# A change to a kernel

A Trainium2 kernel in raw Bass. Each change is traced through the code before it is run; then its result is given, and at the end why.

## The inputs

The reference program's inputs, by name, type and shape:

~~~text
x: float32 [16, 112, 256]
ctx_768: float32 [16, 375, 192]
g_xattn: float32 [2]
g_ffn: float32 [2]
L0_xattn_Wq: float32 [256, 256]
L0_xattn_bq: float32 [256]
L0_xattn_Wk: float32 [192, 256]
L0_xattn_bk: float32 [256]
L0_xattn_Wv: float32 [192, 256]
L0_xattn_bv: float32 [256]
L0_xattn_Wo: float32 [256, 256]
L0_xattn_bo: float32 [256]
L0_ffn_gate_w: float32 [256, 8]
L0_ffn_ew1: float32 [8, 256, 512]
L0_ffn_ew2: float32 [8, 256, 512]
L0_ffn_ew3: float32 [8, 512, 256]
L0_ffn_sw1: float32 [256, 512]
L0_ffn_sw2: float32 [256, 512]
L0_ffn_sw3: float32 [512, 256]
L1_xattn_w_q: float32 [256, 1024]
L1_xattn_w_k: float32 [192, 1024]
L1_xattn_w_v: float32 [192, 1024]
L1_xattn_w_o: float32 [1024, 256]
L1_xattn_b_o: float32 [256]
L1_ffn_W_router: float32 [8, 256]
L1_ffn_b_router: float32 [8]
L1_ffn_experts_inter: float32 [8, 256, 1024]
L1_ffn_experts_out: float32 [8, 1024, 256]
~~~

## The kernel

This version passes the check below. Parts that the changes do not touch are left out, as marked.

~~~python
from contextlib import ExitStack
import concourse.bass as bass
from concourse import mybir
F32 = mybir.dt.float32
F32R = mybir.dt.float32r
I32 = mybir.dt.int32
BF16 = mybir.dt.bfloat16
ALU = mybir.AluOpType
ACT = mybir.ActivationFunctionType
AX = mybir.AxisListType
NB = 16
NQ = 112
D = 256
# ... lines 14 to 17 left out
NC = NK // KC
H = 16
EPS = 1e-5
S_AHEAD, MAX_AHEAD, EXP_AHEAD = 3, 3, 2
HALF = (slice(0, 64), slice(64, 128))
# ... lines 23 to 28 left out
class AttnShape:
    def __init__(self, tag, dh, bias):
        self.tag, self.dh, self.bias = tag, dh, bias
        self.inner = H * dh
        self.mt = self.inner // 128
        self.hpt = H // self.mt
        self.scale = float(dh) ** -0.5
        self.hph = self.hpt // 2
        self.group = 4 if dh == 16 else 2
        self.vw = 128 // self.group
        self.ngroups = H // self.group
        self.turn = 5
        self.late_norm = dh == 16
# ... lines 42 to 44 left out
        self.vparts = 1 if dh == 16 else 2
        self.vwide = self.inner // self.vparts
        self.vheads = H // self.vparts
        self.p_banks = 1 if dh == 16 else 2
        v = [[("v", part, c) for c in range(NC)] for part in range(self.vparts)]
        if dh == 16:
# ... lines 51 to 57 left out
        self.next_out, self.this_out = self.split_steps({s + 1: ps for s, ps in at.items()})
        self.order = [p for s in sorted(at) for p in at[s]]
        self.before = [p for s in sorted(self.next_at) for p in self.next_at[s]]
# ... lines 61 to 64 left out
        self.scalar_only = "n" if dh == 16 else "nv"
# ... lines 66 to 69 left out
    def split_steps(at):
        assert max(at) - H < min(at)
        return {s: ps for s, ps in at.items() if s < H}, {s - H: ps for s, ps in at.items() if s >= H}
# ... lines 73 to 76 left out
    def high(self, t, p):
# ... lines 78 to 82 left out
def walk(eng, turn, step):
    for h in range(turn):
        step(0, h, False, True)
    with eng.Fori(0, NB - 1) as i:
        for h in range(turn, H):
            step(i, h, True, True)
        for h in range(turn):
            step(i + 1, h, True, True)
    for h in range(turn, H):
        step(NB - 1, h, True, False)
# ... lines 93 to 99 stand in the diff
        return ctx.enter_context(nc.sbuf_tensor(f"{T}_{name}", shape, dt))
    def sem(name):
        return keep.enter_context(nc.semaphore(f"{T}_{name}"))
    wq_h, wq_l = sb("wq_h", [128, 2, A.inner], F32R), sb("wq_l", [128, 2, A.inner], F32R)
    wk_h, wk_l = sb("wk_h", [128, 2, A.inner], F32R), sb("wk_l", [128, 2, A.inner], F32R)
    wv_h, wv_l = sb("wv_h", [128, 2, A.inner], F32R), sb("wv_l", [128, 2, A.inner], F32R)
    wo = sb("wo", [128, A.ngroups, D])
# ... lines 107 to 112 left out
    v_sb = sb("v_sb", [128, NC, H, A.vw])
# ... lines 114 to 123 left out
    stats, mv = sb("stats", [128, NB, 6]), sb("mv", [128, NB, 2])
    var, rstd, tmp = sb("var", [128, NB]), sb("rstd", [128, NB]), sb("tmp", [128, NB])
    if A.bias:
# ... lines 127 to 130 left out
        spare = raw.rearrange("p k c n -> p k (c n)")
        inv_wide = spare[:, 0, 0:H * A.vw].rearrange("p (h w) -> p h w", h=H)
# ... lines 133 to 135 left out
    def pb(name):
        return ctx.enter_context(nc.psum_tensor(f"{T}_{name}", [128, 512], F32))
# ... lines 138 to 144 left out
    w_high = sem("w_high")
    w_split = sem("w_split")
    stats_done = sem("stats_done")
    dve_self = sem("dve_self")
    pool_waits = sem("pool_waits")
    std_done = sem("std_done")
    v_filled = sem("v_filled")
# ... lines 152 to 165 left out
    pT_done = sem("pT_done")
    pv_done = sem("pv_done")
    o_out = sem("o_out")
    sums_done = sem("sums_done")
    sums_out = sem("sums_out")
    proj_done = sem("proj_done")
    x_updated = sem("x_updated")
# ... lines 173 to 178 stand in the diff
        sp.dma_start(bo[:, :], dram["bo"]).then_inc(small_loaded, 16)
        sp.dma_start(wo[:, :, :], dram["wo"]).then_inc(small_loaded, 16)
        if A.bias:
            sp.dma_start(bq[:, :], dram["bq"]).then_inc(small_loaded, 16)
# ... lines 183 to 196 stand in the diff
    def _(pool):
        def await_(sem_, value):
            if not (isinstance(value, int) and value <= 0):
                pool.wait_ge(sem_, value)
                pool.sem_inc(pool_waits, 1)
        def split_context(b):
            await_(ctx_loaded, b * 16 + 16)
            await_(piece_done, b * A.np)
            nc.gpsimd.tensor_copy(ctx_h[:, :], ctx_raw[:, 0, :])
            nc.gpsimd.tensor_copy(ctx_b[:, :], ctx_raw[:, 1, :]).then_inc(ctx_high, 1)
            pool.wait_ge(ctx_high, b * 2 + 1)
            nc.gpsimd.tensor_tensor(ctx_l[:, :], ctx_raw[:, 0, :], ctx_h[:, :].bitcast(F32), ALU.subtract)\
                .then_inc(ctx_high, 1)
            pool.wait_ge(ctx_high, b * 2 + 2)
# ... lines 211 to 218 stand in the diff
                                 (q_l[:, :], qT_l[:, m, :, :])):
                last = nc.gpsimd.tensor_tensor(
                    masked, part[:, None, :].bitcast(F32).to_broadcast([128, A.hph, NQ]),
                    head_mask[:, :, :].to_broadcast([128, A.hph, NQ]), ALU.mult)
            last.then_inc(q_masked, 1)
        def double_q(t, m):
            await_(piece_out, A.out(t, ("q", m)))
            ms = slice(m * A.mq, (m + 1) * A.mq)
            for odd, mine in enumerate(HALF):
# ... lines 228 to 233 left out
        def step(b, h, prev, nxt):
            if h == A.split_at and nxt:
                split_context(b + 1)
            if nxt:
                for p in A.next_at.get(h, []):
                    if p[0] == "q":
                        prepare_q(b + 1, p[1])
# ... lines 241 to 254 stand in the diff
            if p[0] == "q" and A.bias:
                act.wait_ge(q_biased, t * 2 + p[1] + 1)
                wait(act, q_masked, t * 2 + p[1])
                for odd, mine in enumerate(HALF):
                    for rows in HALF:
                        last = nc.scalar.copy(q_h[rows, odd, :], q_t[mine, :])
# ... lines 261 to 265 left out
            elif p[0] == "v":
                nc.scalar.activation(v_sb[0:KC, p[2], p[1] * A.vheads:(p[1] + 1) * A.vheads, 0:A.dh],
                                     src[0:KC, 0:A.vwide].rearrange("p (h d) -> p h d", d=A.dh), ACT.Copy)\
# ... lines 269 to 272 left out
            elif p[0] == "q":
                ms = slice(p[1] * A.mq, (p[1] + 1) * A.mq)
                for odd, rows in enumerate(HALF):
                    last = nc.scalar.activation(q_twice[rows, ms, odd, 0, :],
                                                src[rows, 0:A.mq * NQ].rearrange("p (m q) -> p m q", q=NQ), ACT.Copy)
                last.then_inc(piece_high, 1)
            elif p[0] == "k":
                for odd, rows in enumerate(HALF):
                    if A.bias:
                        last = nc.scalar.activation(k_both[rows, p[1], odd, :], src[rows, 0:NKP], ACT.Identity,
                                                    bias=bk[rows, p[1]:p[1] + 1])
                    else:
                        last = nc.scalar.activation(k_both[rows, p[1], odd, :], src[rows, 0:NKP], ACT.Copy)
# ... lines 286 to 321 left out
        if A.late_norm:
            take_sums(NB - 1)
    @block.vector
    def _(dve):
        mine = [0]
        def link(ins):
# ... lines 328 to 353 stand in the diff
            nc.vector.tensor_scalar(xn[0:NQ, :], x_sb[0:NQ, bass.ds(b, 1), :].rearrange("p o d -> p (o d)"),
                                    mv[0:NQ, bass.ds(b, 1), 0], rstd[0:NQ, bass.ds(b, 1)],
                                    ALU.subtract, ALU.mult).then_inc(xn_done, 1)
        def piece_vector(t, p):
            if p not in A.late:
                return
            k = A.piece(p)
            src = p_ps[k % A.p_banks]
            if p[0] == "v":
                dve.wait_ge(piece_done, t * A.np + k + 1)
                out = v_sb[0:KC, p[2], p[1] * A.vheads:(p[1] + 1) * A.vheads, 0:A.dh]
                ins = src[0:KC, 0:A.vwide].rearrange("p (h d) -> p h d", d=A.dh)
                nc.vector.tensor_tensor(out, ins, bv[0:KC, :].rearrange("p (h d) -> p h d", d=A.dh),
                                        ALU.add).then_inc(piece_out, 1)
                return
            if p[0] == "q" and A.bias:
                m = p[1]
                dve.wait_ge(piece_done, t * A.np + k + 1)
                nc.vector.tensor_scalar(q_t[:, :], src[:, 0:NQ], bq[:, m:m + 1], A.scale, ALU.add, ALU.mult)\
                    .then_inc(q_biased, 1)
                dve.wait_ge(q_biased, t * 2 + m + 1)
                dve.wait_ge(piece_high, A.high(t, p))
                wait(dve, q_masked, t * 2 + m)
                for odd, rows in enumerate(HALF):
                    last = nc.vector.tensor_tensor(q_l[rows, :], q_t[rows, :], q_h[rows, odd, :].bitcast(F32),
                                                   ALU.subtract)
                last.then_inc(piece_out, 1)
                return
            dve.wait_ge(piece_high, A.high(t, p))
            if p[0] == "x":
                nc.vector.tensor_tensor(xT_l[:, p[1], :], src[:, 0:NQ], xT_h[:, p[1], :].bitcast(F32),
                                        ALU.subtract).then_inc(piece_out, 1)
            elif p[0] == "q":
                ms = slice(p[1] * A.mq, (p[1] + 1) * A.mq)
                for odd, rows in enumerate(HALF):
                    last = nc.vector.tensor_tensor(
                        qT_l[rows, ms, 0, :], src[rows, 0:A.mq * NQ].rearrange("p (m q) -> p m q", q=NQ),
                        q_twice[rows, ms, odd, 0, :].bitcast(F32), ALU.subtract)
                last.then_inc(piece_out, 1)
            else:
                for odd, rows in enumerate(HALF):
                    high, low = k_both[rows, p[1], odd, :].bitcast(F32), k_both[HALF[1 - odd], p[1], odd, :]
                    if A.bias:
                        last = nc.vector.scalar_tensor_tensor(
                            out=low, in0=src[rows, 0:NKP], scalar=bk[rows, p[1]:p[1] + 1], in1=high,
                            op0=ALU.add, op1=ALU.subtract)
                    else:
                        last = nc.vector.tensor_tensor(low, src[rows, 0:NKP], high, ALU.subtract)
# ... lines 402 to 406 left out
        def normalise(b, h):
# ... lines 408 to 410 left out
            nc.vector.reciprocal(rinv[0:NQ, h:h + 1], rsum[0:NQ, h:h + 1]).then_inc(inv_done, 1)
            dve.wait_ge(inv_done, b * H + h + 1)
            p = probs[0:NQ, h % P_RING, 0:NK]
            nc.vector.tensor_scalar(p, p, rinv[0:NQ, h:h + 1], None, ALU.mult).then_inc(normed, 1)
        def invert_sums(b, g):
# ... lines 416 to 419 left out
            nc.vector.reciprocal(rinv[0:NQ, heads], rsum[0:NQ, heads]).then_inc(inv_done, 1)
            dve.wait_ge(inv_done, 2 * (b * A.ngroups + g) + 1)
            nc.vector.tensor_copy(inv_wide[0:NQ, heads, :], rinv[0:NQ, heads, None].to_broadcast([NQ, A.group, A.vw]))\
                .then_inc(inv_done, 1)
        def take_output(b, half):
# ... lines 425 to 427 left out
            if A.late_norm:
                dve.wait_ge(sums_out, b + 1)
                nc.vector.tensor_tensor(out, ins, o_inv[:, :].rearrange("p (g q) -> p g q", q=NQ), ALU.mult)\
# ... lines 431 to 433 left out
        def update_x(b):
            dve.wait_ge(proj_done, b + 1)
            nc.vector.tensor_tensor(y_sb[0:NQ, :], y_ps[0:NQ, 0:D], bo[0:NQ, :], ALU.add).then_inc(x_updated, 1)
            dve.wait_ge(x_updated, 2 * b + 1)
            xb = x_sb[0:NQ, bass.ds(b, 1), :].rearrange("p o d -> p (o d)")
            nc.vector.scalar_tensor_tensor(out=xb, in0=y_sb[0:NQ, :], scalar=tg[0:NQ, tg_col:tg_col + 1],
                                           in1=xb, op0=ALU.mult, op1=ALU.add).then_inc(x_updated, 1)
# ... lines 441 to 473 left out
    @block.tensor
    def _(pe):
        def products(out, terms):
            for n, (a, b) in enumerate(terms):
                last = nc.tensor.matmul(out, a, b, start=(n == 0), stop=(n == len(terms) - 1))
            return last
        def await_taken(t, p):
            if p in A.late:
                pe.wait_ge(piece_out, A.out(t, p))
            else:
                pe.wait_ge(piece_high, A.high(t, p))
        def piece_tensor(t, p):
# ... lines 486 to 493 left out
            if p[0] == "x":
                pe.wait_ge(xn_done, t + 1)
                nc.tensor.transpose(dst[:, 0:NQ], xn[0:NQ, p[1] * 128:(p[1] + 1) * 128],
                                    ident[0:NQ, 0:NQ]).then_inc(piece_done, 1)
# ... lines 498 to 504 left out
            elif p[0] == "q" and not A.bias:
                pe.wait_ge(piece_high, A.high(t, ("n", p[1])))
                for n in range(A.mq):
                    cols = slice((p[1] * A.mq + n) * 128, (p[1] * A.mq + n + 1) * 128)
                    last = nc.tensor.transpose(dst[:, n * NQ:(n + 1) * NQ], q_rows[0:NQ, cols], ident[0:NQ, 0:NQ])
# ... lines 510 to 536 left out
        def score(b, h):
# ... lines 538 to 542 left out
            rows = HALF[half]
            terms = [(q_twice[:, m, half, v, :], k_both[:, m, half, :]), (qT_l[rows, m, v, :], k_both[rows, m, half, :])]
            products(s_ps[S_BANK[h]][0:NQ, 0:NKP], terms).then_inc(scores, 1)
        def flip(b, h):
            pe.wait_ge(exp_done if A.late_norm else normed, b * H + h + 1)
            wait(pe, pT_done, b * H + h + 1 - T_BANKS)
            for c in range(NC):
                last = nc.tensor.transpose(t_ps[h % T_BANKS][0:KC, c * NQ:(c + 1) * NQ],
                                           probs[0:NQ, h % P_RING, c * KC:(c + 1) * KC], ident[0:NQ, 0:NQ])
# ... lines 552 to 588 left out
        pe.wait_ge(w_split, 3)
# ... lines 590 to 622 left out
E_N = 8
# ... lines 624 to 631 left out
def routing(nc, keep, R, x_sb, ident, consts, dram, prefetch=None):
    ctx = ExitStack()
    T = R["tag"]
    def sb(name, shape, dt=F32):
        return ctx.enter_context(nc.sbuf_tensor(f"{T}_{name}", shape, dt))
    def sem(name):
        return keep.enter_context(nc.semaphore(f"{T}_{name}"))
# ... lines 639 to 642 left out
    stats, mv = sb("stats", [128, NB, 6]), sb("mv", [128, NB, 2])
    var, std, inv, tmp = (sb(n, [128, NB]) for n in ("var", "std", "inv", "tmp"))
    S3 = [128, NB, E_N]
    logit, shifted, ex, top0, top1, both, within, before, slots, picked = (
        sb(n, S3) for n in ("logit", "shifted", "ex", "top0", "top1", "both", "within", "before", "slots", "picked"))
# ... lines 648 to 660 left out
    loaded, stats_done, std_done = sem("loaded"), sem("stats_done"), sem("std_done")
# ... lines 662 to 666 left out
    block = ctx.enter_context(nc.Block())
    @block.sync
    def _(sp):
        sp.dma_start(gw[:, :, :], dram["gw"]).then_inc(loaded, 16)
        if prefetch is not None:
            prefetch(sp)
        if layer == 1:
            sp.dma_start(gb[:, :], dram["gb"]).then_inc(loaded, 16)
        else:
            shared = R["rows"][0:TOKENS, :].rearrange("(b p) d -> p b d", p=NQ)
            sp.wait_ge(xn_done, NB)
            sp.dma_start(shared, xn[0:NQ, :, :]).then_inc(copied, 16)
            sp.wait_ge(copied, 16)
    @block.scalar
    def _(act):
        act.wait_ge(stats_done, 1)
        nc.scalar.activation(std[0:NQ, :], var[0:NQ, :], ACT.Sqrt).then_inc(std_done, 1)
        for b in range(NB):
            act.wait_ge(flipped, b + 1)
            if b >= 2:
                act.wait_ge(gated, b - 1)
            nc.scalar.copy(xT[:, b % 2, :, :], t_ps[b % 2][:, :, 0:NQ]).then_inc(xT_out, 1)
        act.wait_ge(shifted_done, 1)
        nc.scalar.activation(ex[0:NQ, :, :], shifted[0:NQ, :, :], ACT.Exp).then_inc(exp_done, 1)
    @block.tensor
    def _(pe):
        def gate(b):
            pe.wait_ge(xT_out, b + 1)
            for c in range(2):
                last = nc.tensor.matmul(l_ps[0:NQ, b * E_N:(b + 1) * E_N], xT[:, b % 2, c, :], gw[:, c, :],
                                        start=(c == 0), stop=(c == 1))
            last.then_inc(gated, 1)
        pe.wait_ge(loaded, 16 * (1 + layer))
        for b in range(NB):
            pe.wait_ge(xn_done, b + 1)
            if b >= 2:
                pe.wait_ge(xT_out, b - 1)
            for c in range(2):
                last = nc.tensor.transpose(t_ps[b % 2][:, c, 0:NQ], xn[0:NQ, b, c * 128:(c + 1) * 128],
                                           ident[0:NQ, 0:NQ])
            last.then_inc(flipped, 1)
            if b:
                gate(b - 1)
        gate(NB - 1)
        pe.wait_ge(chosen, 1)
        flat = both[0:NQ, :, :].rearrange("p b e -> p (b e)")
        nc.tensor.matmul(c_ps[0:NQ, 0, 0:NB * E_N], consts["earlier"][0:NQ, 0:NQ], flat, start=True, stop=True)
        nc.tensor.matmul(c_ps[0:NQ, 1, 0:NB * E_N], consts["ones"][0:NQ, 0:NQ], flat, start=True, stop=True)\
            .then_inc(counted, 1)
    @block.vector
    def _(dve):
        mine = [0]
        def link(ins):
            mine[0] += 1
            ins.then_inc(dve_self, 1)
            dve.wait_ge(dve_self, mine[0])
# ... lines 723 to 734 left out
        ts(var[q, :], mv[q, :, 1], EPS, None, ALU.add).then_inc(stats_done, 1)
        dve.wait_ge(std_done, 1)
# ... lines 737 to 741 left out
        for b in range(NB):
            ts(xn[q, b, :], x_sb[q, b, :], mv[q, b, 0:1], inv[q, b:b + 1], ALU.subtract, ALU.mult).then_inc(xn_done, 1)
# ... lines 744 to 763 left out
        if layer == 1:
# ... lines 765 to 770 left out
            tt(both[q, :, :], top0[q, :, :], top1[q, :, :], ALU.add).then_inc(chosen, 1)
        else:
            tt(both[q, :, :], top0[q, :, :], top1[q, :, :], ALU.add).then_inc(chosen, 1)
# ... lines 774 to 809 left out
            link(ts(ntile[q, :], ntile[q, :], float(ROWS), float(R["first"]), ALU.mult, ALU.add))
# ... lines 811 to 816 left out
            link(nc.vector.tensor_reduce(R["weight"][q, k, :], picked[q, :, :], AX.X, ALU.add))
        link(nc.vector.tensor_copy(R["slot"][q], slot_f[q]))
# ... lines 819 to 823 left out
def scatter_rows(nc, R, scattered):
    for b in range(NB):
        for k in range(2):
            nc.gpsimd.indirect_dma_start(
                out=R["rows"], out_offset=bass.IndirectOffsetOnAxis(ap=R["scatter_to"][0:NQ, k, b:b + 1], axis=0),
                in_=R["xn"][0:NQ, b, :], in_offset=None, bounds_check=R["rows"].shape[0] - 1,
                oob_is_err=False).then_inc(scattered, 16)
# ... lines 831 to 836 left out
def experts0(nc, keep, R, w12, w3, w_loaded, rows_out, ident, prefetch):
    ctx = ExitStack()
    rows_in, table = R["rows"], R["table"]
    def sb(name, shape, dt=F32):
        return ctx.enter_context(nc.sbuf_tensor(f"e0_{name}", shape, dt))
    def sem(name):
        return keep.enter_context(nc.semaphore(f"e0_{name}"))
# ... lines 844 to 854 left out
    stored = [sem(f"stored{n}") for n in range(2)]
# ... lines 856 to 876 left out
    block = ctx.enter_context(nc.Block())
    @block.sync
    def _(sp):
        def load(i, n):
            if isinstance(i, int) and 2 * i + n == SH_TILES:
                sp.wait_ge(scattered, SCATTERED)
            wait(sp, x_flipped, 2 * i + n - 1)
            sp.dma_start(xg[:, n, :], in_v[2 * i + n]).then_inc(xg_loaded[n], 16)
        load(0, 0)
        load(0, 1)
        prefetch(sp)
        def step(i, n, ahead):
            if ahead == 2:
                load(i + 1, n)
            sp.wait_ge(y_out, 2 * i + n + 1)
            sp.dma_start(out_v[2 * i + n], y[:, n, :]).then_inc(stored[n], 16)
        tiles(sp, step)
        sp.wait_ge(stored[0], 16 * (NT // 2 + 1))
        sp.wait_ge(stored[1], 16 * (NT // 2))
    @block.gpsimd
    def _(pool):
        scatter_rows(nc, R, scattered)
        pool.wait_ge(scattered, SCATTERED)
    @block.tensor
    def _(pe):
# ... lines 902 to 960 left out
    def _(act):
        def take_x(i, n):
            act.wait_ge(x_flipped, 2 * i + n + 1)
            wait(act, h_done, 2 * i + n - 1)
            nc.scalar.copy(xT[:, n, :, :], xT_ps[:, 0:2, :]).then_inc(xT_out, 1)
        def silu(i, n):
            act.wait_ge(h_done, 2 * i + n + 1)
            wait(act, g_done, 2 * i + n - 1)
            nc.scalar.activation(s[:, n, :], h1[n][:, :], ACT.Silu).then_inc(s_done, 1)
        take_x(0, 0)
        take_x(0, 1)
        silu(0, 0)
        def step(i, n, ahead):
            act.wait_ge(g_flipped, 2 * i + n + 1)
            wait(act, y_done, 2 * i + n - 1)
            nc.scalar.copy(gT[:, n, :, :], gT_ps[n][:, :, :]).then_inc(gT_out, 1)
            if ahead:
                silu(*((i, 1) if n == 0 else (i + 1, 0)))
            if ahead == 2:
                take_x(i + 1, n)
        tiles(act, step)
    @block.vector
    def _(dve):
        def gated(i, n):
            dve.wait_ge(s_done, 2 * i + n + 1)
            wait(dve, g_flipped, 2 * i + n - 1)
            nc.vector.tensor_tensor(g[:, n, :], s[:, n, :], h2[n][:, :], ALU.mult).then_inc(g_done, 1)
        gated(0, 0)
        def step(i, n, ahead):
            if ahead:
                gated(*((i, 1) if n == 0 else (i + 1, 0)))
            dve.wait_ge(y_done, 2 * i + n + 1)
            wait(dve, stored[n], i * 16)
            nc.vector.tensor_copy(y[:, n, :], y_ps[:, 0, :]).then_inc(y_out, 1)
        tiles(dve, step)
    ctx.close()
def experts1(nc, keep, R, w_in, w_out, w_loaded, rows_out, ident, load_w):
    ctx = ExitStack()
    def sb(name, shape, dt=F32):
        return ctx.enter_context(nc.sbuf_tensor(f"e1_{name}", shape, dt))
    def sem(name):
        return keep.enter_context(nc.semaphore(f"e1_{name}"))
# ... lines 1003 to 1007 left out
    parts = sb("parts", [128, 2, 2, 2, half], F32R)
# ... lines 1009 to 1016 left out
    def pb(name):
        return ctx.enter_context(nc.psum_tensor(f"e1_{name}", [128, 512], F32))
# ... lines 1019 to 1022 left out
    stored = sem("stored")
    scattered = sem("scattered")
    w_high, win_low, wout_low = sem("w_high"), sem("win_low"), sem("wout_low")
    x_flipped, x_high, xT_out, h_done, h_high, h_out = (
        sem(n) for n in ("x_flipped", "x_high", "xT_out", "h_done", "h_high", "h_out"))
# ... lines 1028 to 1034 left out
    def experts(eng, step):
        step(0, 0, 2)
        step(0, 1, 2)
        with eng.Fori(1, E_N // 2 - 1) as i:
# ... lines 1039 to 1042 left out
    def behind(i, n):
        return (i, 1) if n == 0 else (i + 1, 0)
# ... lines 1045 to 1048 left out
    block = ctx.enter_context(nc.Block())
    @block.sync
    def _(sp):
        def load_x(i, n):
            wait(sp, x_flipped, 2 * i + n - 1)
            src = in_v[2 * i + n]
            sp.dma_start(xg[:, n, 0:2, :], src[0:2 * ROWS, :].rearrange("(r p) d -> p r d", p=ROWS))\
                .then_inc(xg_loaded[n], 16)
            sp.dma_start(xg[0:tail, n, 2, :], src[2 * ROWS:CAP, :]).then_inc(xg_loaded[n], 16)
        sp.wait_ge(scattered, SCATTERED)
        for n in range(2):
            load_x(0, n)
        def step(i, n, ahead):
            if ahead == 2:
                load_x(i + 1, n)
                sp.wait_ge(w_high, CHUNKS * (2 * i + n + 1))
                sp.wait_ge(win_low, 2 * i + n + 1)
                sp.wait_ge(wout_low, 2 * i + n + 1)
                load_w(sp, i + 1, n)
        experts(sp, step)
    @block.gpsimd
    def _(pool):
        def await_(sem_, value):
            if not (isinstance(value, int) and value <= 0):
                pool.wait_ge(sem_, value)
                pool.sem_inc(pool_waits, 1)
        def low_out(i, n):
            await_(w_high, CHUNKS * (2 * i + n) + CHUNKS)
            nc.gpsimd.tensor_tensor(parts[:, 1, n, 1, :], w_raw[1][:, n, :], parts[:, 0, n, 1, :].bitcast(F32),
                                    ALU.subtract).then_inc(wout_low, 1)
        scatter_rows(nc, R, scattered)
        pool.wait_ge(scattered, SCATTERED)
        low_out(0, 0)
        def step(i, n, ahead):
            if ahead:
                low_out(*behind(i, n))
            await_(y_act, 2 * i + n + 1)
            await_(y_dve, 2 * i + n + 1)
            dst = out_v[2 * i + n]
            pool.dma_start(dst[0:2 * ROWS, :].rearrange("(r p) d -> p r d", p=ROWS), y[:, 0:2, :]).then_inc(stored, 16)
            pool.dma_start(dst[2 * ROWS:CAP, :], y[0:tail, 2, :]).then_inc(stored, 16)
        experts(pool, step)
        pool.wait_ge(stored, 32 * E_N)
    @block.tensor
    def _(pe):
        def products(out, terms):
            for n, (a, b) in enumerate(terms):
                last = nc.tensor.matmul(out, a, b, start=(n == 0), stop=(n == len(terms) - 1))
            return last
        def flip_x(i, n):
            pe.wait_ge(xg_loaded[n], 32 * (i + 1))
            wait(pe, xT_out, 2 * i + n)
            for c in range(2):
                for r, k in ROWT:
                    last = nc.tensor.transpose(x_ps[c][:, r * ROWS:r * ROWS + k],
                                               xg[0:k, n, r, c * 128:(c + 1) * 128], ident[0:k, 0:k])
            last.then_inc(x_flipped, 1)
        def flip_y(i, n):
# ... lines 1107 to 1110 left out
            for r, k in ROWT:
                for m in range(2):
                    last = nc.tensor.transpose(y_ps[r // 2][0:k, (r % 2) * D + m * 128:(r % 2) * D + (m + 1) * 128],
                                               yT[:, m, r * ROWS:r * ROWS + k], ident[:, :])
            last.then_inc(y_flipped, 1)
        flip_x(0, 0)
        def step(i, n, ahead):
# ... lines 1118 to 1131 left out
            if ahead:
                flip_x(*behind(i, n))
# ... lines 1134 to 1143 left out
    def await_y(eng, i, n):
        eng.wait_ge(y_flipped, 2 * i + n + 1)
        wait(eng, stored, 32 * (2 * i + n))
    @block.scalar
    def _(act):
        def round_w(i, n, part):
            if part == 0:
                act.wait_ge(w_loaded[n], 32 * (i + 1))
                wait(act, yT_done, 2 * i + n - 1)
            cols = slice(part % 2 * F1, (part % 2 + 1) * F1)
            nc.scalar.copy(parts[:, 0, n, part // 2, cols], w_raw[part // 2][:, n, cols]).then_inc(w_high, 1)
        def round_x(i, n):
            act.wait_ge(x_flipped, 2 * i + n + 1)
            wait(act, h_done, (2 * i + n - 1) * KH)
            for c in range(2):
                last = nc.scalar.copy(xT_h[:, n, c, :], x_ps[c][:, 0:CAP])
            last.then_inc(x_high, 1)
        for part in range(CHUNKS):
            round_w(0, 0, part)
        round_x(0, 0)
        def step(i, n, ahead):
            e = 2 * i + n
            for m in range(KH):
                act.wait_ge(h_done, e * KH + m + 1)
                if m == 0:
                    wait(act, yT_done, e)
                nc.scalar.activation(hT_h[:, m, :], h_ps[m % 4][:, 0:CAP], ACT.Relu).then_inc(h_high, 1)
                if ahead and m % 2 == 1:
                    round_w(*behind(i, n), m // 2)
            if not is_first(i, n):
                bi, bn = before(i, n)
                await_y(act, bi, bn)
                nc.scalar.copy(y[:, 0:2, :], y_ps[0][:, :].rearrange("p (r d) -> p r d", d=D)).then_inc(y_act, 1)
            if ahead:
                round_x(*behind(i, n))
            act.wait_ge(yT_done, e + 1)
            wait(act, y_flipped, e)
            nc.scalar.copy(yT[:, 0, :], yT_ps[0][:, 0:CAP]).then_inc(yT_act, 1)
        experts(act, step)
        await_y(act, E_N // 2 - 1, 1)
        nc.scalar.copy(y[:, 0:2, :], y_ps[0][:, :].rearrange("p (r d) -> p r d", d=D)).then_inc(y_act, 1)
    @block.vector
    def _(dve):
        def low_in(i, n, part):
            dve.wait_ge(w_high, CHUNKS * (2 * i + n) + part + 1)
            cols = slice(part * F1, (part + 1) * F1)
            low = nc.vector.tensor_tensor(parts[:, 1, n, 0, cols], w_raw[0][:, n, cols],
                                          parts[:, 0, n, 0, cols].bitcast(F32), ALU.subtract)
            if part:
                low.then_inc(win_low, 1)
        def low_x(i, n):
            dve.wait_ge(x_high, 2 * i + n + 1)
            for c in range(2):
                last = nc.vector.tensor_tensor(xT_l[:, n, c, :], x_ps[c][:, 0:CAP], xT_h[:, n, c, :].bitcast(F32),
                                               ALU.subtract)
# ... lines 1199 to 1202 left out
        def step(i, n, ahead):
            e = 2 * i + n
            for m in range(KH):
                dve.wait_ge(h_high, e * KH + m + 1)
                nc.vector.scalar_tensor_tensor(out=hT_l[:, m, :], in0=h_ps[m % 4][:, 0:CAP], scalar=0.0,
                                               in1=hT_h[:, m, :].bitcast(F32), op0=ALU.max,
                                               op1=ALU.subtract).then_inc(h_out, 1)
                if ahead and m in (3, 7):
                    low_in(*behind(i, n), m // 4)
# ... lines 1212 to 1215 left out
            if ahead:
                low_x(*behind(i, n))
            dve.wait_ge(yT_done, e + 1)
            wait(dve, y_flipped, e)
            nc.vector.tensor_copy(yT[:, 1, :], yT_ps[1][:, 0:CAP]).then_inc(yT_dve, 1)
        experts(dve, step)
# ... lines 1222 to 1274 stand in the diff
            return keep.enter_context(nc.sbuf_tensor(name, shape, dt))
        x_sb = sb("x_sb", [128, NB, D])
        ident = sb("ident", [128, 128])
        g_sb, tg = sb("g_sb", [128, 4]), sb("tg", [128, 4])
        consts = {"earlier": sb("earlier", [128, 128]), "ones": sb("ones", [128, 128]),
                  "before": sb("before", [128, E_N, E_N]), "list_at": sb("list_at", [128, E_N]),
                  "tile_rows": sb("tile_rows", [128, 16]), "tile_no": sb("tile_no", [128, RT_TILES])}
        slots = [sb(f"slot{n}", [128, 2, NB], I32) for n in range(2)]
        weights = [sb(f"weight{n}", [128, 2, NB]) for n in range(2)]
# ... lines 1284 to 1287 left out
        out0 = nc.dram_tensor("rows_out0", (n_rows0, D), F32, kind="Internal").ap()
        in1 = nc.dram_tensor("rows_in1", (E_N * CAP, D), F32, kind="Internal").ap()
        out1 = nc.dram_tensor("rows_out1", (E_N * CAP, D), F32, kind="Internal").ap()
        loaded = keep.enter_context(nc.semaphore("loaded"))
        zeroed = keep.enter_context(nc.semaphore("zeroed"))
        cleared = keep.enter_context(nc.semaphore("cleared"))
        w_loaded = keep.enter_context(nc.semaphore("w_loaded"))
        raw_loaded = [[keep.enter_context(nc.semaphore(f"{w}{n}_loaded")) for w in ("wq", "wk", "wv")] for n in range(2)]
        layer0, attention1, layer1 = (keep.enter_context(ExitStack()) for _ in range(3))
        w12 = layer0.enter_context(nc.sbuf_tensor("w12", [128, (E_N + 1) * 4 * F0], F32))
        w3 = layer0.enter_context(nc.sbuf_tensor("w3", [128, (E_N + 1) * 4 * D], F32))
        raw0 = ExitStack()
        raw = [raw0.enter_context(nc.sbuf_tensor("raw0", [128, 3, 2, H * 16], F32))[:, :, :, :]]
        def load_raw(sp, n):
            for k, w in enumerate(("wq", "wk", "wv")):
                sp.dma_start(raw[n][:, k, :, :], I[f"a{n}_{w}"]).then_inc(raw_loaded[n][k], 16)
        with nc.sbuf_tensor("zeros", [128, 7 * D], F32) as zeros, nc.Block() as block:
            @block.sync
            def _(sp):
                load_raw(sp, 0)
                small = [(x_sb[0:NQ], I["x"]), (ident[:, :], I["ident"]), (g_sb[:, :], I["g"]),
                         (consts["earlier"][:, :], I["earlier"]), (consts["before"][:, :, :], I["before"]),
                         (consts["list_at"][:, :], I["list_at"]), (consts["tile_rows"][:, :], I["tile_rows"]),
                         (consts["tile_no"][:, :], I["tile_no"])]
                for dst, src in small:
                    sp.dma_start(dst, src).then_inc(loaded, 16)
                sp.wait_ge(loaded, 16 * len(small))
            @block.gpsimd
            def _(pool):
                nc.gpsimd.memset(zeros[:, :], 0.0).then_inc(zeroed, 1)
                nc.gpsimd.memset(consts["ones"][:, :], 1.0)
                pool.wait_ge(zeroed, 1)
                v0 = in0[TOKENS:, :].rearrange("(p r) d -> p (r d)", p=128)
                for n in range(5):
                    pool.dma_start(v0[:, n * 7 * D:(n + 1) * 7 * D], zeros[:, :]).then_inc(cleared, 16)
                v1 = in1.rearrange("(p r) d -> p (r d)", p=NQ)
                for n in range(4):
                    pool.dma_start(v1[:, n * 5 * D:(n + 1) * 5 * D], zeros[0:NQ, 0:5 * D]).then_inc(cleared, 16)
                pool.wait_ge(cleared, 16 * 9)
            @block.scalar
            def _(act):
                act.wait_ge(loaded, 16 * 8)
                nc.scalar.activation(tg[:, :], g_sb[:, :], ACT.Tanh)
        def route(n, xn):
            return {"xn": xn, "scatter_to": scatter_to, "tag": f"r{n}", "layer": n, "slot": slots[n], "weight": weights[n], "table": table,
                    "rows": (in0, in1)[n], "first": (TOKENS, 0)[n], "tg": tg[:, 2 * n + 1:2 * n + 2]}
        def load_experts(sp, e):
            sp.dma_start(w12[:, e * 4 * F0:(e + 1) * 4 * F0], I["e0_w12"][e]).then_inc(w_loaded, 16)
            sp.dma_start(w3[:, e * 4 * D:(e + 1) * 4 * D], I["e0_w3"][e]).then_inc(w_loaded, 16)
        attention(nc, keep, AttnShape("a0", 16, True), x_sb, ident, tg, 0, raw[0], raw_loaded[0],
                  {k[3:]: v for k, v in I.items() if k.startswith("a0_")} | {"ctx": I["ctx"]}, load_experts)
        raw0.close()
        raw.append(attention1.enter_context(nc.sbuf_tensor("raw1", [128, 3, 2, H * 64], F32, side="right"))[:, :, :, :])
        with nc.sbuf_tensor("xn0", [128, NB, D], F32) as xn:
# ... lines 1342 to 1351 stand in the diff
        w1_loaded = [keep.enter_context(nc.semaphore(f"w1_loaded{n}")) for n in range(2)]
        win_v = I["e1_w_in"].rearrange("e (c p) i -> e p c i", p=128)
        wout_v = I["e1_w_out"].rearrange("e (k p) d -> e p k d", p=128)
        def load_w(sp, i, n):
            sp.dma_start(w_in[:, n, :, :], win_v[2 * i + n]).then_inc(w1_loaded[n], 16)
            sp.dma_start(w_out[:, n, :, :], wout_v[2 * i + n]).then_inc(w1_loaded[n], 16)
# ... lines 1358 to 1360 left out
        with nc.sbuf_tensor("xn1", [128, NB, D], F32) as xn:
            R = route(1, xn)
            routing(nc, keep, R, x_sb, ident, consts, {"gw": I["r1_gw"], "gb": I["r1_gb"]}, load_first)
            experts1(nc, keep, R, w_in, w_out, w1_loaded, out1, ident, load_w)
        combine(nc, keep, R, x_sb, out1, out)
def kernel(**inputs):
# ... lines 1367 to 1370 left out
    i = {k: np.asarray(v) for k, v in inputs.items()}
    def columns(a, rows=128):
        return a.reshape(-1, rows, a.shape[-1]).transpose(1, 0, 2)
    def context_rows(a):
        o = np.empty((128, 2, a.shape[-1]), f)
        o[:, 0], o[:64, 1], o[64:, 1] = a[:128], a[128:], a[128:]
        return o
    def wide(a):
        return np.broadcast_to(a, (128,) + a.shape)
    ctxT = np.zeros((NB, 128, 2, NKP), f)
    for b in range(NB):
        ctxT[b, :, :, :NK] = context_rows(i["ctx_768"][b].T)
# ... lines 1383 to 1389 left out
    arrays = {
        "x": i["x"].transpose(1, 0, 2), "ctx": ctxT, "ident": np.eye(128, dtype=f),
# ... lines 1392 to 1398 left out
        "a0_bq": i["L0_xattn_bq"].reshape(2, 128).T, "a0_bk": i["L0_xattn_bk"].reshape(2, 128).T,
# ... lines 1400 to 1406 left out
        "r1_gw": columns(i["L1_ffn_W_router"].T), "r1_gb": wide(i["L1_ffn_b_router"]),
        "e1_w_in": i["L1_ffn_experts_inter"], "e1_w_out": i["L1_ffn_experts_out"],
    }
    arrays = {f"in_{k}": np.ascontiguousarray(v) for k, v in arrays.items()}
    nc = bacc.Bacc("TRN2", target_bir_lowering=False, num_devices=1)
    aps = {k[3:]: nc.dram_tensor(k, v.shape, mybir.dt.from_np(v.dtype), kind="ExternalInput").ap()
           for k, v in arrays.items()}
    out = nc.dram_tensor("out_x", (TOKENS, D), F32, kind="ExternalOutput").ap()
    flamingo(nc, aps, out)
    got = run_bass_kernel_spmd(nc, [arrays], core_ids=[0]).results[0]["out_x"]
    return got.reshape(NB, NQ, D)
~~~

## The check

Each version is built for the chip and then run in the instruction-level simulator with its race detector on. The run must end, and the outputs must be finite and agree with the reference within bounds. A version can fail by a data race, a semaphore race, a deadlock, NaN or inf, wrong values, a read of memory that it has not written, or a refusal by the build. The simulator fills memory that was never written with NaN and refuses most reads of bytes that still belong to an earlier tile.

## Change 1, to the kernel above

~~~diff
--- before.py
+++ after.py
@@ -93,7 +93,7 @@
 def wait(eng, sem, value):
     if not (isinstance(value, int) and value <= 0):
         eng.wait_ge(sem, value)
-def attention(nc, keep, A, x_sb, ident, tg, tg_col, raw, raw_loaded, dram, load_experts=None):
+def attention(nc, keep, A, x_sb, ident, tg, tg_col, raw, raw_loaded, dram, load_experts=None, first=None):
     T = A.tag
     ctx = ExitStack()
     def sb(name, shape, dt=F32):
@@ -173,6 +173,8 @@
     SPLIT = [(wq_h, wq_l), (wk_h, wk_l), (wv_h, wv_l)]
     n_small = 2 + (4 if A.bias else 0)
     block = ctx.enter_context(nc.Block())
+    if first is not None:
+        combined = first(ctx)
     @block.sync
     def _(sp):
         sp.dma_start(ctx_raw[:, :, :], dram["ctx"][0]).then_inc(ctx_loaded, 16)
@@ -183,14 +185,16 @@
             sp.dma_start(bk[:, :], dram["bk"]).then_inc(small_loaded, 16)
             sp.dma_start(bv[:, :], dram["bv"]).then_inc(small_loaded, 16)
             sp.dma_start(head_mask[:, :, 0], dram["head_mask"]).then_inc(small_loaded, 16)
-        first = 1
+        if first is not None:
+            combined.sync(sp)
+        start = 1
         if load_experts is not None:
             for b in range(1, E_N + 2):
                 sp.wait_ge(ctx_split, b)
                 sp.dma_start(ctx_raw[:, :, :], dram["ctx"][b]).then_inc(ctx_loaded, 16)
                 load_experts(sp, b - 1)
-            first = E_N + 2
-        with sp.Fori(first, NB) as b:
+            start = E_N + 2
+        with sp.Fori(start, NB) as b:
             sp.wait_ge(ctx_split, b)
             sp.dma_start(ctx_raw[:, :, :], dram["ctx"][b]).then_inc(ctx_loaded, 16)
     @block.gpsimd
@@ -211,8 +215,12 @@
             nc.gpsimd.tensor_tensor(ctx_b[64:128, :], ctx_raw[64:128, 1, :], ctx_b[64:128, :].bitcast(F32),
                                     ALU.subtract).then_inc(ctx_split, 1)
             await_(ctx_split, b + 1)
-        nc.gpsimd.memset(v_sb[:, :, :, :], 1.0).then_inc(v_filled, 1)
-        split_context(0)
+        if A.vw > A.dh:
+            nc.gpsimd.memset(v_sb[:, :, :, :], 1.0).then_inc(v_filled, 1)
+        if first is not None:
+            combined.pool(pool, lambda: split_context(0))
+        else:
+            split_context(0)
         def mask_q(t, m):
             await_(piece_out, A.out(t, ("q", m)))
             for part, masked in ((q_h[:, 0, :], q_twice[:, m, 0, :, :]), (q_h[:, 1, :], q_twice[:, m, 1, :, :]),
@@ -241,14 +249,18 @@
         walk(pool, A.turn, step)
     @block.scalar
     def _(act):
-        act.wait_ge(stats_done, 1)
-        nc.scalar.activation(rstd[0:NQ, :], var[0:NQ, :], ACT.Sqrt).then_inc(std_done, 1)
+        def root():
+            act.wait_ge(stats_done, 1)
+            nc.scalar.activation(rstd[0:NQ, :], var[0:NQ, :], ACT.Sqrt).then_inc(std_done, 1)
+        if first is None:
+            root()
         for n, (high, _) in enumerate(SPLIT):
             act.wait_ge(raw_loaded[n], 16)
             nc.scalar.copy(high[:, :, :], raw[:, n, :, :]).then_inc(w_high, 1)
+        if first is not None:
+            root()
         if A.bias:
             act.wait_ge(small_loaded, 16 * n_small)
-        act.wait_ge(v_filled, 1)
         def piece_scalar(t, p):
             k = A.piece(p)
             src = p_ps[k % A.p_banks]
@@ -328,26 +340,43 @@
             mine[0] += 1
             ins.then_inc(dve_self, 1)
             dve.wait_ge(dve_self, mine[0])
-        for b in range(NB):
-            last = nc.vector.bn_stats(stats[0:NQ, b, :], x_sb[0:NQ, b, :])
+        def low(n):
+            dve.wait_ge(w_high, n + 1)
+            nc.vector.tensor_tensor(SPLIT[n][1][:, :, :], raw[:, n, :, :], SPLIT[n][0][:, :, :].bitcast(F32),
+                                    ALU.subtract).then_inc(w_split, 1)
+        def invert():
+            dve.wait_ge(std_done, 1)
+            link(nc.vector.reciprocal(tmp[0:NQ, :], rstd[0:NQ, :]))
+            link(nc.vector.tensor_tensor(rstd[0:NQ, :], tmp[0:NQ, :], tmp[0:NQ, :], ALU.mult))
+            link(nc.vector.tensor_tensor(var[0:NQ, :], rstd[0:NQ, :], var[0:NQ, :], ALU.mult))
+            link(nc.vector.tensor_scalar(var[0:NQ, :], var[0:NQ, :], -0.5, 1.5, ALU.mult, ALU.add))
+            link(nc.vector.tensor_tensor(rstd[0:NQ, :], tmp[0:NQ, :], var[0:NQ, :], ALU.mult))
+        def batch_stats(b):
+            return nc.vector.bn_stats(stats[0:NQ, b, :], x_sb[0:NQ, b, :])
+        if first is not None:
+            def between(b):
+                last = batch_stats(b)
+                if b in (2, 5, 8):
+                    low((b - 2) // 3)
+                return last
+            last = combined.vector(dve, between)
+        else:
+            for b in range(NB):
+                last = batch_stats(b)
         link(last)
         for b in range(NB):
             last = nc.vector.bn_aggr(mv[0:NQ, b, :], stats[0:NQ, b, :])
         link(last)
         nc.vector.tensor_scalar(var[0:NQ, :], mv[0:NQ, :, 1], EPS, None, ALU.add).then_inc(stats_done, 1)
-        for n, (high, low) in enumerate(SPLIT):
-            dve.wait_ge(w_high, n + 1)
-            nc.vector.tensor_tensor(low[:, :, :], raw[:, n, :, :], high[:, :, :].bitcast(F32),
-                                    ALU.subtract).then_inc(w_split, 1)
-            if n == 0:
-                dve.wait_ge(std_done, 1)
-                link(nc.vector.reciprocal(tmp[0:NQ, :], rstd[0:NQ, :]))
-                link(nc.vector.tensor_tensor(rstd[0:NQ, :], tmp[0:NQ, :], tmp[0:NQ, :], ALU.mult))
-                link(nc.vector.tensor_tensor(var[0:NQ, :], rstd[0:NQ, :], var[0:NQ, :], ALU.mult))
-                link(nc.vector.tensor_scalar(var[0:NQ, :], var[0:NQ, :], -0.5, 1.5, ALU.mult, ALU.add))
-                link(nc.vector.tensor_tensor(rstd[0:NQ, :], tmp[0:NQ, :], var[0:NQ, :], ALU.mult))
+        if first is None:
+            low(0)
+        invert()
+        if first is None:
+            low(1)
+            low(2)
         dve.wait_ge(small_loaded, 16 * n_small)
-        dve.wait_ge(v_filled, 1)
+        if A.vw > A.dh:
+            dve.wait_ge(v_filled, 1)
         def layernorm(b):
             if not isinstance(b, int) or b > 0:
                 dve.wait_ge(piece_done, (b - 1) * A.np + A.piece(("x", 1)) + 1)
@@ -1222,53 +1251,73 @@
         await_y(dve, E_N // 2 - 1, 1)
         nc.vector.tensor_copy(y[0:tail, 2, :], y_ps[1][0:tail, 0:D]).then_inc(y_dve, 1)
     ctx.close()
-def combine(nc, keep, R, x_sb, rows, out):
-    ctx = ExitStack()
-    T = R["tag"]
-    def sem(name):
-        return keep.enter_context(nc.semaphore(f"{T}_{name}"))
-    K = 2 if out is not None else 3
+class Combination:
     RING = 4
-    got = ctx.enter_context(nc.sbuf_tensor(f"{T}_got", [128, RING, 3, D], F32))
-    gathered = [sem(f"gathered{n}") for n in range(RING)]
-    shared_in = [sem(f"shared_in{n}") for n in range(RING)]
-    added, stored = sem("added"), sem("x_stored")
-    block = ctx.enter_context(nc.Block())
-    @block.gpsimd
-    def _(pool):
+    def __init__(self, nc, keep, ctx, R, x_sb, rows, out):
+        self.nc, self.R, self.x_sb, self.rows, self.out = nc, R, x_sb, rows, out
+        T = R["tag"]
+        def sem(name):
+            return keep.enter_context(nc.semaphore(f"{T}_{name}"))
+        self.K = 2 if out is not None else 3
+        self.got = ctx.enter_context(nc.sbuf_tensor(f"{T}_got", [128, self.RING, 3, D], F32))
+        self.gathered = [sem(f"gathered{n}") for n in range(self.RING)]
+        self.shared_in = [sem(f"shared_in{n}") for n in range(self.RING)]
+        self.added, self.stored = sem("added"), sem("x_stored")
+    def pool(self, pool, aside=None):
+        nc, slot = self.nc, self.R["slot"]
         for b in range(NB):
-            if b >= RING:
-                pool.wait_ge(added, K * (b - RING + 1))
+            if b == self.RING and aside is not None:
+                aside()
+            if b >= self.RING:
+                pool.wait_ge(self.added, self.K * (b - self.RING + 1))
             for k in range(2):
                 nc.gpsimd.indirect_dma_start(
-                    out=got[0:NQ, b % RING, k, :], out_offset=None, in_=rows,
-                    in_offset=bass.IndirectOffsetOnAxis(ap=R["slot"][0:NQ, k, b:b + 1], axis=0),
-                    bounds_check=rows.shape[0] - 1, oob_is_err=False).then_inc(gathered[b % RING], 16)
-    @block.sync
-    def _(sp):
-        if K == 3:
+                    out=self.got[0:NQ, b % self.RING, k, :], out_offset=None, in_=self.rows,
+                    in_offset=bass.IndirectOffsetOnAxis(ap=slot[0:NQ, k, b:b + 1], axis=0),
+                    bounds_check=self.rows.shape[0] - 1, oob_is_err=False).then_inc(self.gathered[b % self.RING], 16)
+    def sync(self, sp):
+        if self.K == 3:
             for b in range(NB):
-                if b >= RING:
-                    sp.wait_ge(added, K * (b - RING + 1))
-                sp.dma_start(got[0:NQ, b % RING, 2, :], rows[b * NQ:(b + 1) * NQ, :]).then_inc(shared_in[b % RING], 16)
+                if b >= self.RING:
+                    sp.wait_ge(self.added, self.K * (b - self.RING + 1))
+                sp.dma_start(self.got[0:NQ, b % self.RING, 2, :], self.rows[b * NQ:(b + 1) * NQ, :])\
+                    .then_inc(self.shared_in[b % self.RING], 16)
         else:
             for b in range(NB):
-                sp.wait_ge(added, K * (b + 1))
-                sp.dma_start(out[b * NQ:(b + 1) * NQ, :], x_sb[0:NQ, b, :]).then_inc(stored, 16)
-            sp.wait_ge(stored, 16 * NB)
-    @block.vector
-    def _(dve):
+                sp.wait_ge(self.added, self.K * (b + 1))
+                sp.dma_start(self.out[b * NQ:(b + 1) * NQ, :], self.x_sb[0:NQ, b, :]).then_inc(self.stored, 16)
+            sp.wait_ge(self.stored, 16 * NB)
+    def vector(self, dve, behind=None):
+        nc, K = self.nc, self.K
+        last = None
         for b in range(NB):
-            dve.wait_ge(gathered[b % RING], 16 * 2 * (b // RING + 1))
+            dve.wait_ge(self.gathered[b % self.RING], 16 * 2 * (b // self.RING + 1))
             if K == 3:
-                dve.wait_ge(shared_in[b % RING], 16 * (b // RING + 1))
+                dve.wait_ge(self.shared_in[b % self.RING], 16 * (b // self.RING + 1))
             for k in range(K):
-                w = R["weight"][0:NQ, k, b:b + 1] if k < 2 else R["tg"][0:NQ]
+                w = self.R["weight"][0:NQ, k, b:b + 1] if k < 2 else self.R["tg"][0:NQ]
                 if k:
-                    dve.wait_ge(added, K * b + k)
-                nc.vector.scalar_tensor_tensor(out=x_sb[0:NQ, b, :], in0=got[0:NQ, b % RING, k, :], scalar=w,
-                                               in1=x_sb[0:NQ, b, :], op0=ALU.mult, op1=ALU.add).then_inc(added, 1)
-    ctx.close()
+                    dve.wait_ge(self.added, K * b + k)
+                nc.vector.scalar_tensor_tensor(out=self.x_sb[0:NQ, b, :], in0=self.got[0:NQ, b % self.RING, k, :],
+                                               scalar=w, in1=self.x_sb[0:NQ, b, :], op0=ALU.mult,
+                                               op1=ALU.add).then_inc(self.added, 1)
+            if behind is not None:
+                dve.wait_ge(self.added, K * (b + 1))
+                last = behind(b)
+        return last
+def combine(nc, keep, R, x_sb, rows, out):
+    with ExitStack() as ctx:
+        parts = Combination(nc, keep, ctx, R, x_sb, rows, out)
+        block = ctx.enter_context(nc.Block())
+        @block.gpsimd
+        def _(pool):
+            parts.pool(pool)
+        @block.sync
+        def _(sp):
+            parts.sync(sp)
+        @block.vector
+        def _(dve):
+            parts.vector(dve)
 def flamingo(nc, I, out):
     with ExitStack() as keep:
         def sb(name, shape, dt=F32):
@@ -1342,10 +1391,10 @@
             R = route(0, xn)
             routing(nc, keep, R, x_sb, ident, consts, {"gw": I["r0_gw"]})
             experts0(nc, keep, R, w12, w3, w_loaded, out0, ident, lambda sp: load_raw(sp, 1))
-        combine(nc, keep, R, x_sb, out0, None)
         layer0.close()
         attention(nc, keep, AttnShape("a1", 64, False), x_sb, ident, tg, 2, raw[1], raw_loaded[1],
-                  {k[3:]: v for k, v in I.items() if k.startswith("a1_")} | {"ctx": I["ctx"]})
+                  {k[3:]: v for k, v in I.items() if k.startswith("a1_")} | {"ctx": I["ctx"]},
+                  first=lambda ctx: Combination(nc, keep, ctx, R, x_sb, out0, None))
         attention1.close()
         w_in = layer1.enter_context(nc.sbuf_tensor("w_in", [128, 2, 2, F1], F32))
         w_out = layer1.enter_context(nc.sbuf_tensor("w_out", [128, 2, F1 // 128, D], F32))
~~~

### Trace

1. The hunks in order.
 - `attention` gains `first=None`.
 - After the Block is entered, `combined = first(ctx)` allocates `got` and creates the combination's semaphores.
 - Sync: `combined.sync(sp)` is inserted, and the local `first` becomes `start`.
 - Pool: the `v_sb` memset becomes conditional on `A.vw > A.dh`, and `split_context(0)` moves inside `combined.pool` when `first` is given.
 - Scalar: `root()` (rstd, `std_done`) goes after the weight copies when `first` is given, and the `v_filled` wait goes.
 - Vector: `low`, `invert` and `batch_stats` are factored out, and `low` and `batch_stats` are interleaved with the combination; the `v_filled` wait becomes conditional.
 - `combine` becomes the class `Combination` (`got`, `gathered`, `shared_in`, `added`, `stored`) with a thin wrapper.
 - `flamingo`: the first `combine` call goes, and attention a1 receives a lambda.

2. Names. Sync formerly assigned `first = 1` locally, which would shadow the parameter; it is now `start`, with both uses changed. In `_(dve)`, `low` is a function, while `piece_vector` has `high, low = ...`; that makes `low` local to `piece_vector`, which never calls the function. `SPLIT[n][1]` and `SPLIT[n][0]` are the old low and high. `combined` is read only under `first is not None`. The lambda is called during the call, when `R` is still `route(0, xn)`; its `slot`, `weight` and `tg` entries live in `keep`. The closed `xn0` tile is not used by the combination. This closes.

3. Allocation. `got` is 4·3·256·4 = 12288 bytes per partition. It is entered after the Block, so `ctx.close()` frees it before the Block exits. Can another tensor take those bytes while the block runs? Nothing is allocated between the two exits, so no. `layer0.close()` now precedes the combination; it frees `w12` and `w3`, which only the experts read, while `rows_out0` is DRAM. The a1 total cannot be formed, because many tensors are left out. Among what is printed are six weights of 8 KiB, `wo` 8 KiB, `raw1` 24 KiB and `x_sb` 16 KiB, 96 KiB together, against about 208 KiB usable by the Trainium skill's SBUF page. A residual space risk remains.

4. The removed memset. a0: group 4, `vw` 32, `dh` 16, so it is kept. a1: group 2, `vw` 64, `dh` 64, so it is omitted. Does a1 read a `v_sb` byte that nobody wrote? The v pieces write `v_sb[0:KC, p[2], p[1]*8:(p[1]+1)*8, 0:64]` with `p[1]` in 0, 1 and `p[2]` over all NC. That covers 16 heads and every column of rows 0 to KC-1. The product's operand lines are left out; the printed transposes produce `t_ps[...][0:KC, ...]`, which has KC contraction rows. No printed line reads rows past KC.

5. The removed waits. In a1 neither scalar nor vector waits on `v_filled`, which is never incremented there. In a0, does scalar write `v_sb` before the memset ends? `scalar_only` is "n" for dh 16 and "nv" for dh 64, and the vector branch adds `bv` for v pieces. The vector still executes `dve.wait_ge(v_filled, 1)` in a0 before `piece_vector`, and PE takes late pieces through `piece_out`, which follows that wait. So the ones columns reach PE ordered behind the memset, provided the omitted scalar dispatch skips v in a0; the biased vector write over the same bytes makes a second, unbiased scalar write senseless. Whether any left-out line also waits on `v_filled` is not shown.

6. Ring, with K = 3 and RING = 4. Pool trips b = 0..3 issue eight gathers without a wait. At b = 4 pool runs `split_context(0)`, then waits `added >= 3`; at b = 15 it waits `added >= 36`. Sync uses the same thresholds. Vector at b waits `gathered[b%4] >= 32*(b//4+1)` and `shared_in[b%4] >= 16*(b//4+1)`: for b = 0, 32 and 16; for b = 6, slot 2, 64 and 32; for b = 15, slot 3, 128 and 64. Can an increment of b+4 satisfy a wait of b? The gather for b+4 is issued only after `added >= 3*(b+1)`, whose increments follow the vector's wait for b. Two DMAs share a count within a slot, but the wait is for their full sum of 32, so the Trainium skill's DMA warning about partial counts is met. All of `got` is landed before it is read and read before it is overwritten.

7. Who finished the sources? Experts0's sync ends with waits on `stored[0]` and `stored[1]` for every tile, so `out0` is complete. `slot` and `weight` were written in the routing block.

8. `x_sb`. For b, products k = 1, 2 wait `added >= 3b+k`; then `dve.wait_ge(added, 3(b+1))` precedes `bn_stats` of x[b]. The vector engine's page says its pipeline drain does not make a same-engine read after write safe, and this semaphore wait supplies the order. At b = 0 the values are 1, 2, 3; at b = 15 they are 46, 47, 48. Later x reads on the vector follow these waits.

9. Interleaved `low`. b = 2, 5, 8 give n = 0, 1, 2, with waits `w_high >= 1, 2, 3`. `between` returns the statistics instruction, not the low one; at b = 15 no low follows, so `link(last)` increments `dve_self` on the final `bn_stats` as before, and the queue is strict FIFO by the skill. `w_split` still reaches 3. For a0, `low(0)`, `invert()`, `low(1)`, `low(2)` reproduces the old order.

10. Is there a cycle? In a1 scalar waits `raw_loaded`, prefetched in experts0, so its copies raise `w_high` to 3 without the vector; then `root()` waits `stats_done`. Had root stayed in front, vector at b = 2 would wait for `w_high` and scalar for `stats_done`; the move avoids this. `invert` waits `std_done` only after raising `stats_done`. Pool's aside waits `ctx_loaded >= 16`, from sync's first DMA, and pool's own counts. `await_(piece_done, 0)` is skipped. Sync at b = 4 waits `added >= 3`, needing only the first gathers and its own first copies. Sync then loads context 1 after `ctx_split >= 1`, which pool produced at its trip 4. No cycle appears.

11. Old bytes and end of block. `got` may overlap experts memory, but sync and pool in experts0 end on completion waits, and vector consumes all of its gathers. The layer 1 `combine` uses K = 2 and the same body, waiting `stored >= 256`; closing order there is block, then `got`, as before. The names `r0_...` and `r1_...` stay distinct. Engines and operands are unchanged: indirect DMA on GPSIMD, `scalar_tensor_tensor` on SBUF operands starting at partition 0.

12. No fault follows from the printed lines. The riskiest access is `bn_stats` on x[b] inside the interleaving, closed by `dve.wait_ge(self.added, K * (b + 1))`; next is unfilled `v_sb`, closed by full coverage of rows 0 to KC-1. What remains open is SBUF space and the omitted lines that touch `v_filled`. The forecast is a pass.

Verdict before the run: it passes the check (chance of passing: 84 in 100).

### Result

The version failed with a data race.

~~~text
RaceCondition: Serialization hazard (Pool instruction with Q7 core 4 reading SBUF partitions 64-79 then Pool instruction with Q7 core 0 reading SBUF partitions 64-79): the earlier instruction completes at semaphore $198 >= 32 and engine Pool has only waited for $198 >= 0 when the current instruction issues; two Q7 cores both reading, or both writing, the same 16 SBUF partitions at the same time can corrupt data and hang the Pool engine (seen on trn2 hardware). Make the Pool engine wait for the earlier instruction's completion before it issues the current one.
Earlier instruction:
I-3125 :  PL DMACopy out=[dt.float32@r0_got_set+256:[[3072, 112], [1, 256]]] in=[dt.float32@rows_out0_set:[[256, 6272], [1, 256]], dt.int32@slot0_set+16:[[32, 112], [1, 1]], R[Pool_val_6271_3123]] queue=qPoolDynamic mode=Copy oob_is_err=False cce_op=AluOpType.bypass single_packet=False ant_dge_precooked=False  update:S[r0_gathered0]+=16
Current instruction:
I-3151 :  PL TensorTensor wait:S[a1_ctx_high]>=2 out=[dt.float32r@a1_ctx_b_set+24064:[[376, 64], [1, 376]]] in=[dt.float32@a1_ctx_raw_set+48504:[[752, 64], [1, 376]], dt.float32@a1_ctx_b_set+24064:[[376, 64], [1, 376]]] op=AluOpType.subtract  update:S[a1_ctx_split]++1
~~~

## Trying a fix

I-3125 is the gather for b = 0, k = 1: `r0_got_set+256` and `slot0_set+16` are k = 1, and its completion brings `r0_gathered0` to 32. I-3151 is the subtraction on `ctx_b[64:128]` in `split_context(0)`. Its cores count from partition 64, so core 0 reads partitions 64-79, which core 4 reads for the gather. `combined.pool` now runs that split after eight gathers, with no Pool wait on `gathered`; `aside()` set it off. Pool must wait for 32 on all four slots before `aside()`; waits there keep the gathers ahead of the split. The same slip follows the loop: later splits, and likely other Pool work, come after gathers that Pool has not awaited. Each slot ends at 4·32 = 128, so Pool waits for that too.

~~~diff
--- before.py
+++ after.py
@@ -1268,4 +1268,6 @@
         for b in range(NB):
             if b == self.RING and aside is not None:
+                for n in range(self.RING):
+                    pool.wait_ge(self.gathered[n], 32)
                 aside()
             if b >= self.RING:
@@ -1276,4 +1278,7 @@
                     in_offset=bass.IndirectOffsetOnAxis(ap=slot[0:NQ, k, b:b + 1], axis=0),
                     bounds_check=self.rows.shape[0] - 1, oob_is_err=False).then_inc(self.gathered[b % self.RING], 16)
+        if aside is not None:
+            for n in range(self.RING):
+                pool.wait_ge(self.gathered[n], 32 * (NB // self.RING))
     def sync(self, sp):
         if self.K == 3:
~~~

Before the split, each slot has exactly two gathers, so 32 means that both completed; after the loop each has eight, so 128 does. No later gather can increment a slot before Pool passes the first waits. The waits need only gathers already issued, or `added` from the vector engine, which needs no second context by then. No space is added. What remains is a second fault hidden by the first, perhaps in a left-out line. Chance of passing: 85 in 100.

The patched version passed the check.

The run confirms that the check no longer reports the race; on a chip the patched version was not run. The waits for 32 cure the fault and give up the overlap of the split with the first gathers. "The same slip follows the loop" is false for later splits: they wait for `piece_done`, which follows `xn_done` and so the whole combination. The final waits likely repeat that order, and no run tested either hunk alone. "Likely other Pool work" is a guess at left-out lines.

## Why change 1 failed

The message brings the deciding rule: two Q7 cores must not both read, or both write, the same 16 partitions at once. The Trainium skill's GPSIMD page adds that consecutive Pool instructions are no barrier between cores. In the passing kernel `combine` had a Block of its own, ended before attention's; that boundary likely ordered the two.

Such an overlap is a danger on a chip too: the message reports corruption and a Pool hang on trn2 hardware.

The trace in hindsight. Step 6 set down the very facts, "Pool trips b = 0..3 issue eight gathers without a wait. At b = 4 pool runs `split_context(0)`", but tested only the ring's data: who writes, reads and reuses `got`. It did not ask whether a Pool DMA and a Pool compute instruction with different buffers can interfere.

Step 10 treated the aside solely as a deadlock question. Step 11 closed with "Engines and operands are unchanged", although the neighbours on Pool had changed: compute now stood among unfinished gathers. Step 12's forecast of a pass fell with this, and its ranking of risky accesses left the Pool neighbours out.

The printed code held the pieces, though the rule itself came with the message: `ap=slot[0:NQ, k, b:b + 1]` and `ctx_raw[64:128, 1, :]` start at different partitions, and `split_context` contains no wait on `gathered`. For the later splits, the wait in step 10's `await_(piece_done, 0)` is no longer skipped, and it orders them after the gathers; the first split had no such wait. The patched version gives it one.

To carry over. When a change brings two Pool instructions together, compute or indirect DMA in either order, compare the start partitions of their SBUF operands. Where different cores would both read, or both write, the same 16 partitions, check that a wait by Pool, directly or through another engine's semaphore, or an explicit Pool drain, as at a Block's end, puts the earlier one's completion before Pool issues the later one.
